# A change to a kernel

A Trainium2 kernel in raw Bass. Each change is traced through the code before it is run; then its result is given, and at the end why.

## The inputs

From the reference program:

~~~python
kernel_name = 'mk_perceiver_d2_seqx_r4_6a7776'
~~~

The reference program's inputs, by name, type and shape:

~~~text
x: float32 [16, 64, 256]
ctx_1024: float32 [16, 1024, 256]
L0_xattn_Wq: float32 [256, 16, 64]
L0_xattn_bq: float32 [16, 64]
L0_xattn_Wk: float32 [256, 16, 64]
L0_xattn_bk: float32 [16, 64]
L0_xattn_Wv: float32 [256, 16, 64]
L0_xattn_bv: float32 [16, 64]
L0_xattn_Wo: float32 [16, 64, 256]
L0_xattn_bo: float32 [256]
L0_attn_wq: float32 [256, 64]
L0_attn_bq: float32 [64]
L0_attn_wqc: float32 [64, 128]
L0_attn_bqc: float32 [128]
L0_attn_wqr: float32 [256, 128]
L0_attn_bqr: float32 [128]
L0_attn_wkv: float32 [256, 64]
L0_attn_bkv: float32 [64]
L0_attn_wkr: float32 [256, 128]
L0_attn_bkr: float32 [128]
L0_attn_wkc: float32 [64, 128]
L0_attn_bkc: float32 [128]
L0_attn_wv: float32 [64, 256]
L0_attn_bv: float32 [256]
L0_attn_wo: float32 [256, 256]
L0_attn_bo: float32 [256]
L0_ffn_theta: float32 [256, 256]
L0_ffn_phi: float32 [256, 256]
L0_ffn_theta_noise: float32 [256, 256]
L0_ffn_phi_noise: float32 [256, 256]
L1_xattn_gamma_x: float32 [256]
L1_xattn_beta_x: float32 [256]
L1_xattn_gamma_l: float32 [256]
L1_xattn_beta_l: float32 [256]
L1_xattn_Wq: float32 [256, 512]
L1_xattn_Wkv: float32 [256, 1024]
L1_xattn_Wo: float32 [512, 256]
L1_attn_Wq: float32 [256, 1024]
L1_attn_Wk: float32 [256, 1024]
L1_attn_Wv: float32 [256, 1024]
L1_attn_Wpost: float32 [1024, 256]
L1_ffn_Wr: float32 [256, 8]
L1_ffn_W1: float32 [8, 256, 1024]
L1_ffn_W2: float32 [8, 1024, 256]
~~~

## The kernel

This version passes the check below. Parts that the changes do not touch are left out, as marked.

~~~python
from contextlib import ExitStack
import numpy as np
import concourse.bass as bass
from concourse import mybir
F32 = mybir.dt.float32
BF16 = mybir.dt.bfloat16
F32R = mybir.dt.float32r
ACT = mybir.ActivationFunctionType
ALU = mybir.AluOpType
AX = mybir.AxisListType
P = 128
B, S, D = 16, 64, 256
T = B * S // P
BT = P // S
KD = D // P
CTX = 1024
KC = CTX // P
BANK = 512
PIECE = CTX // 4
# ... lines 20 to 23 left out
M4, M5 = 4, 8
KEYS = CTX + S
# ... lines 26 to 31 left out
        self.sem, self.n = sem, 0
    def next(self):
        self.n += 1
        return self.n
# ... lines 36 to 48 left out
def semaphores(nc, ctx, k):
    def signal(name):
        return ctx.enter_context(nc.semaphore(name))
# ... lines 52 to 58 left out
    k.own_dve, k.own_pool, k.var_ready, k.sd_ready = (
        signal(n) for n in ("own_dve", "own_pool", "var_ready", "sd_ready"))
    k.p_lT, k.p_q, k.p1_proj, k.p1_qbk, k.p1_S, k.p1_T, k.p1_PV, k.p1_OB, k.p1_out = (
        signal(n) for n in ("p_lT", "p_q", "p1_proj", "p1_qbk", "p1_S", "p1_T", "p1_PV", "p1_OB", "p1_out"))
    k.v1_xs, k.v1_xT, k.v1_q, k.v1_qlow, k.v1_qbk, k.v1_nb, k.v1_P, k.v1_PTlow, k.v1_u, k.v1_at, k.v1_y, k.v1_x, \
        k.v1_stats = (signal("v1_" + n) for n in ("xs", "xT", "q", "qlow", "qbk", "nb", "P", "PTlow", "u", "at", "y",
                                                  "x", "stats"))
    k.a1_qhigh, k.a1_exp, k.a1_PThigh = (signal("a1_" + n) for n in ("qhigh", "exp", "PThigh"))
    k.g_cT, k.g1_rows, k.v1_bias = signal("g_cT"), signal("g1_rows"), signal("v1_bias")
    k.v_xs, k.p_xT, k.v_xT = signal("v_xs"), signal("p_xT"), signal("v_xT")
    k.p2_c, k.p2_r, k.p2_v, k.p2_S, k.p2_T, k.p2_o, k.p2_oT, k.p2_out = (
        signal("p2_" + n) for n in ("c", "r", "v", "S", "T", "o", "oT", "out"))
    k.v2_mask, k.v2_rot, k.v2_v, k.v2_sub, k.v2_smT, k.v2_o, k.v2_oT, k.v2_x = (
        signal("v2_" + n) for n in ("mask", "rot", "v", "sub", "smT", "o", "oT", "x"))
    k.a2_c, k.a2_cc, k.a2_qk, k.a2_exp, k.a2_smT = (signal("a2_" + n) for n in ("c", "cc", "qk", "exp", "smT"))
    k.g2_km = signal("g2_km")
    k.v3_angle, k.a3_trig, k.p3_mm, k.a3_sq, k.v3_sum, k.a3_root, k.v3_x = (
        signal(n) for n in ("v3_angle", "a3_trig", "p3_mm", "a3_sq", "v3_sum", "a3_root", "v3_x"))
    k.d_g4, k.g4_made, k.g5_zero, k.v4_var, k.a4_sd, k.v4_rows = (
# ... lines 78 to 85 stand in the diff
    k.v4_lat = signal("v4_lat")
    k.v5_var, k.a5_sd, k.v5_xs, k.v5_xT, k.v5_v, k.v5_sub, k.v5_P, k.v5_smT, k.v5_x = (
        signal("v5_" + n) for n in ("var", "sd", "xs", "xT", "v", "sub", "P", "smT", "x"))
    k.p5_xT, k.p5_qkv, k.p5_S, k.p5_T, k.p5_o, k.p5_out = (
        signal("p5_" + n) for n in ("xT", "qkv", "S", "T", "o", "out"))
    k.a5_qkv, k.a5_exp, k.a5_smT, k.a5_gelu = (signal("a5_" + n) for n in ("qkv", "exp", "smT", "gelu"))
    k.v6_logit, k.v6_pick, k.v6_slots, k.v6_xe, k.v6_h, k.v6_y, k.v6_x = (
        signal("v6_" + n) for n in ("logit", "pick", "slots", "xe", "h", "y", "x"))
    k.p6_logit, k.p6_route, k.p6_xe, k.p6_H, k.p6_Y, k.p6_out = (
        signal("p6_" + n) for n in ("logit", "route", "xe", "H", "Y", "out"))
    k.a6_xe, k.a6_h, k.a6_high = (signal("a6_" + n) for n in ("xe", "h", "high"))
def storage(nc, ctx, k):
    def sb(name, shape, stack=ctx, dt=F32):
        return stack.enter_context(nc.sbuf_tensor(name, shape, dt))
# ... lines 100 to 103 left out
    k.banks = [ctx.enter_context(nc.psum_tensor(f"bank{n}", [P, 2 * BANK], F32)) for n in range(4)]
# ... lines 105 to 108 left out
    k.ident, k.ones = sb("ident", [P, P]), sb("ones", [P, P])
# ... lines 110 to 120 left out
    k.bq1, k.bk1, k.bv1 = (sb(n, [P, M1]) for n in ("bq1", "bk1", "bv1"))
    k.bo1 = sb("bo1", [P, D])
    k.mask, k.ident16 = sb("mask", [P, S], dt=BF16), sb("ident16", [P, P], dt=BF16)
    k.mean_c, k.rstd_c = sb("mean_c", [P, B * KC]), sb("rstd_c", [P, B * KC])
    with ExitStack() as tmp:
# ... lines 126 to 132 stand in the diff
        k.w_qkv2, k.b_qkv2 = sb("w_qkv2", [P, KD, P], tmp), sb("b_qkv2", [P, 1], tmp)
        k.w_c2, k.w_r2 = sb("w_c2", [P, 2, P], tmp), sb("w_r2", [P, 4, KD, P], tmp)
        k.b_c2, k.b_r2 = sb("b_c2", [P, 2], tmp), sb("b_r2", [P, 4], tmp)
        k.w_v2, k.b_v2 = sb("w_v2", [P, D], tmp), sb("b_v2", [P, D], tmp)
        k.w_o2, k.b_o2 = sb("w_o2", [P, KD, D], tmp), sb("b_o2", [P, D], tmp)
# ... lines 138 to 196 left out
    sb("weights4", [P, 4 * KD * M4 * P])
    k.w_v4, k.rope4, k.gb4 = sb("w_v4", [P, KD, M4 * P]), sb("rope4", [P, 2, CTX]), sb("gb4", [P, 4, D])
    k.w_o4 = sb("w_o4", [P, M4, D])
# ... lines 200 to 202 left out
    k.ctx_buf = [sb("ctx_buf0", [P, KC, D])]
    k.kl4, k.attn4 = sb("kl4", [P, M4, BT, S]), sb("attn4", [P, M4, P])
    k.ctx_buf.append(sb("ctx_buf1", [P, KC, D]))
    k.kcs4 = sb("kcs4", [P, 2, CTX])
    k.Wo5_last = k.kcs4[:, :, :].rearrange("p u c -> p (u c)").rearrange("p (m d) -> p m d", m=M5)
    with ExitStack() as tmp:
        k.xT4, k.lat4 = sb("xT4", [P, KD, P], tmp), two("lat4", [P, BT, D], tmp)
# ... lines 210 to 217 stand in the diff
        [k.big[:, 4096 * n:4096 * n + 2048].rearrange("p (k f) -> p k f", k=KD) for n in range(2)]
    k.w2_ring = [k.ctx_buf[0][:, :, :], k.ctx_buf[1][:, :, :]] + \
        [k.big[:, 4096 * n + 2048:4096 * n + 4096].rearrange("p (f d) -> p f d", d=D) for n in range(2)]
def bank(k, n):
    return k.banks[n // 2][:, (n % 2) * BANK:(n % 2 + 1) * BANK]
def sync_program(sp, k, g, out):
# ... lines 224 to 238 left out
    sp.dma_start(k.bo1[:, :], everywhere("L0_xattn_bo")).then_inc(k.d_w1, 16)
# ... lines 240 to 245 left out
    sp.dma_start(k.b_qkv2[0:DC, :], g["L0_attn_bq"].unsqueeze(1)).then_inc(k.d_w2, 16)
    sp.dma_start(k.b_qkv2[DC:2 * DC, :], g["L0_attn_bkv"].unsqueeze(1)).then_inc(k.d_w2, 16)
# ... lines 248 to 251 left out
    for n, (w, v) in enumerate((("L0_attn_wqr", "L0_attn_bqr"), ("L0_attn_wkr", "L0_attn_bkr"))):
        bc = g[("L0_attn_bqc", "L0_attn_bkc")[n]]
        sp.dma_start(k.b_c2[:, n:n + 1], bc.unsqueeze(1)).then_inc(k.d_w2, 16)
        sp.dma_start(k.w_r2[:, 2 * n, :, :], rows(w)).then_inc(k.d_w2, 16)
        sp.dma_start(k.b_r2[:, 2 * n:2 * n + 1], g[v].unsqueeze(1)).then_inc(k.d_w2, 16)
        for h in range(2):
            to, fro = slice(h * HF, (h + 1) * HF), slice((1 - h) * HF, (2 - h) * HF)
            sp.dma_start(k.w_r2[:, 2 * n + 1, :, to], rows(w)[:, :, fro]).then_inc(k.d_w2, 16)
            sp.dma_start(k.b_r2[to, 2 * n + 1:2 * n + 2], g[v][fro].unsqueeze(1)).then_inc(k.d_w2, 16)
# ... lines 261 to 272 left out
    sp.dma_start(k.beta4[:, :], g["beta4"]).then_inc(k.d_w4, 16)
# ... lines 274 to 277 left out
    def pieces4(b, pieces):
        for n in pieces:
            at = 4 * b + n
            if at >= 2:
                sp.wait_ge(k.g4_normed, at - 1)
            sp.dma_start(k.row4[at % 2], stats_flat[:, at * PIECE:(at + 1) * PIECE].partition_broadcast(P)
                         ).then_inc(k.d_row[at % 2], 16)
# ... lines 285 to 291 left out
    sp.dma_start(k.w_k4[:, :, :], rows("L1_xattn_Wkv")[:, :, 0:M4 * P]).then_inc(k.d_g4, 16)
    sp.dma_start(k.gamma4[:, :], g["gamma4"]).then_inc(k.d_g4, 16)
    sp.dma_start(k.w_q4[:, :, :], rows("L1_xattn_Wq")).then_inc(k.d_w4, 16)
    sp.wait_ge(k.v4_stats, 2)
# ... lines 296 to 302 left out
    sp.dma_start(k.w_v4[:, :, :], rows("L1_xattn_Wkv")[:, :, M4 * P:2 * M4 * P]).then_inc(k.d_w4, 16)
# ... lines 304 to 315 left out
    for t in range(T):
# ... lines 317 to 319 left out
        if t:
            sp.wait_ge(k.p4_A, 8 * t)
# ... lines 322 to 332 left out
        if t < T - 1:
            pieces4(2 * t + 2, range(2, 4))
            sp.wait_ge(k.p4_A, 8 * t + 4)
# ... lines 336 to 339 left out
    sp.wait_ge(k.g4_normed, 4 * B)
    sp.wait_ge(k.d_w5, 16 * 2 * T)
    sp.dma_start(k.Wq5_last, rows("L1_attn_Wq")).then_inc(k.d_w5, 16)
    sp.wait_ge(k.p4_S, 8 * T)
    sp.wait_ge(k.d_w5, 16 * (2 * T + 1))
    sp.dma_start(k.Wo5_last, Wo5_rows).then_inc(k.d_w5, 16)
    sp.wait_ge(k.p4_K, 16 * T)
# ... lines 347 to 351 left out
    sp.wait_ge(k.p4_A, 4 * B)
# ... lines 353 to 365 left out
def pool_program(pool, k):
    own = Own(k.own_pool)
    pool.memset(k.ones[:, :], 1.0).then_inc(own.sem, 1)
    own.next()
    pool.memset(k.ident[:, :], 0.0).then_inc(own.sem, 1)
# ... lines 371 to 375 left out
    def split(raw, high, low, part, cols):
        src = raw[:, part, cols]
        one = k.ones[:, 0:1].unsqueeze(2).broadcast_to(list(src.shape))
        pool.tensor_tensor(high[:, part, cols], src, one, ALU.mult).then_inc(own.sem, 1)
# ... lines 380 to 383 left out
        for kk in range(KD):
# ... lines 385 to 387 left out
    def rows(b, half):
# ... lines 389 to 391 left out
        for c in (4 * half, 4 * half + 2):
            split(k.ctx_raw[b % 2], *k.ctx_hl[b % 2], slice(c, c + 2),
                  slice(0, D)).then_inc(k.g1_rows, 1)
# ... lines 395 to 422 left out
    def columns_normed4(b):
        pool.wait_ge(k.d_ctxT[b % 2], 16 * (B // 2 + b // 2 + 1))
        for n in range(4):
            row, at = k.row4[n % 2], k.stage4[:, :, n * PIECE:(n + 1) * PIECE]
            pool.wait_ge(k.d_row[n % 2], 16 * (2 * b + n // 2 + 2 - n % 2))
            pool.tensor_tensor(at, at, row[:, 0:1, :].broadcast_to([P, KD, PIECE]), ALU.subtract).then_inc(own.sem, 1)
            pool.wait_ge(own.sem, own.next())
            pool.tensor_tensor(at, at, row[:, 1:2, :].broadcast_to([P, KD, PIECE]),
                               ALU.mult).then_inc(k.g4_normed, 1)
    def columns_low4(b):
        for hf in range(2):
            cols = slice(hf * BANK, (hf + 1) * BANK)
            for kk in range(KD):
                pool.wait_ge(k.a4_cT, 4 * b + 2 * hf + kk + 1)
# ... lines 437 to 442 left out
    for u in range(2):
        pool.memset(k.lat4[u][S:P, :, :], 0.0).then_inc(k.g4_made, 1)
        pool.wait_ge(k.g4_made, 2 * u + 1)
        pool.memset(k.probT4[u][S:P, KC, :], 0.0).then_inc(k.g4_made, 1)
# ... lines 447 to 468 left out
def scalar_program(act, k, g):
# ... lines 470 to 479 left out
    QP, TP = bank(k, 6), (bank(k, 4), bank(k, 5))
    def query_high(q):
# ... lines 482 to 484 left out
        act.activation(k.qp1[q % 2][0][:, :, :], QP.rearrange("p (k n) -> p k n", k=KD),
                       ACT.Copy).then_inc(k.a1_qhigh, 1)
    def exponentials(q, pr):
# ... lines 488 to 490 left out
        act.activation(k.prob1[pr][:, :], k.banks[pr][:, :], ACT.Exp, bias=k.nb1[pr][:, 0:1], scale=SCALE1,
                       accum_out=k.rs1[pr][:, 0:1]).then_inc(k.a1_exp, 1)
    def transposed_high(q, pr):
        for hf in range(2):
# ... lines 495 to 497 left out
            act.activation(k.probT1[0][:, hf * 4:(hf + 1) * 4, pr * P:(pr + 1) * P],
                           TP[hf].rearrange("p (c q) -> p c q", c=4), ACT.Copy).then_inc(k.a1_PThigh, 1)
# ... lines 500 to 503 left out
    def compressed(t, ps):
        act.wait_ge(k.p2_c, t + 1)
        act.activation(k.c2[:, :], ps[:, 0:P], ACT.Gelu, bias=k.b_qkv2[:, 0:1]).then_inc(k.a2_c, 1)
    def queries_keys(t, ps):
# ... lines 508 to 511 left out
        act.activation(k.kT2[:, 0, :], ps[:, P:2 * P], ACT.Gelu,
                       bias=k.b_c2[:, 1:2]).then_inc(k.a2_cc, 1)
# ... lines 514 to 516 left out
    def exponentials2(t):
        act.wait_ge(k.v2_sub, t + 1)
        act.activation(k.sm2[:, :, :], k.sm2[:, :, :], ACT.Exp, scale=1.0 / 4.0).then_inc(k.a2_exp, 1)
    def weights2(t):
        act.wait_ge(k.p2_T, 2 * t + 2)
        act.activation(k.smT2[:, 4:8, :], TP[1].rearrange("p (j q) -> p j q", j=4), ACT.Copy).then_inc(k.a2_smT, 1)
# ... lines 523 to 574 left out
    SPS, MISC, U = k.banks[1], bank(k, 6), bank(k, 7)
    def context_columns(b):
        for hf in range(2):
            cols = slice(hf * BANK, (hf + 1) * BANK)
            act.wait_ge(k.g4_normed, 4 * b + 2 * hf + 2)
            if b:
                act.wait_ge(k.p4_K, 8 * b - 1 + hf)
            else:
                act.wait_ge(k.p1_PV, 4 * B)
            for kk in range(KD):
                act.activation(k.ctxT_hl4[0][:, kk, cols], k.stage4[:, kk, cols], ACT.Copy).then_inc(k.a4_cT, 1)
    def turned_queries(t, ps):
        act.wait_ge(k.v4_q, 2 * t + 2)
        for h in range(2):
            for u in range(2):
                at, to = h * S + (1 - u) * 32, h * S + u * 32
                m = act.activation(k.q_bd4[to:to + 32, 1, :, :, h * S:(h + 1) * S],
                                   ps[at:at + 32, :].rearrange("p (m b q) -> p m b q", m=M4, b=BT), ACT.Copy,
                                   scale=1.0 - 2.0 * u)
        m.then_inc(k.a4_qkl, 1)
    def latent_keys(t, ps):
        act.wait_ge(k.p4_kl, t + 1)
        act.activation(k.kl4[:, :, :, :], ps.rearrange("p (m b q) -> p m b q", m=M4, b=BT),
                       ACT.Copy).then_inc(k.a4_qkl, 1)
    def exponentials4(q):
        p = q % 2
# ... lines 601 to 622 stand in the diff
        act.activation(k.sd[:, first:t + 1], k.sd[:, first:t + 1], ACT.Sqrt).then_inc(k.a5_sd, 1)
    def queries5(t, ps=TP):
        qz = k.qz5[:, :, :].rearrange("p m (b x) -> p m b x", x=S)[:, :, 0:3:2, :]
        act.wait_ge(k.g5_zero, 3)
        act.wait_ge(k.p5_qkv, 3 * t + 1)
        for hf in range(2):
            m = act.activation(qz[:, 4 * hf:4 * hf + 4, :, :], ps[hf].rearrange("p (m b x) -> p m b x", m=4, b=BT),
                               ACT.Copy)
        m.then_inc(k.a5_qkv, 1)
    def keys5(t, ps=TP):
# ... lines 633 to 648 left out
    def exponentials5(t):
        act.wait_ge(k.v5_sub, t + 1)
        act.activation(k.sm5[:, :, :, :], k.sm5[:, :, :, :], ACT.Exp, scale=1.0 / 8.0).then_inc(k.a5_exp, 1)
    def transposed5(t, ps=TP):
        act.wait_ge(k.p5_T, 2 * t + 2)
        act.activation(k.smT5[:, 4:8, :], ps[1].rearrange("p (m q) -> p m q", m=4), ACT.Copy).then_inc(k.a5_smT, 1)
    def averages5(t, ps=TP):
# ... lines 656 to 709 left out
    def high6(t):
        act.wait_ge(k.v_xs, 16 + t + 1)
        act.activation(k.xn_hl[0][:, t, :], k.xn[:, t, :], ACT.Copy).then_inc(k.a6_high, 1)
# ... lines 713 to 731 left out
    for kk in range(KD):
        act.wait_ge(k.p6_xe, 2 + kk + 1)
        act.activation(k.xe[:, kk, BANK:2 * BANK], bank(k, 4 + 2 * kk + 1), ACT.Copy).then_inc(k.a6_xe, 1)
    act.wait_ge(k.v6_pick, 2)
    act.activation(k.soft6[:, :, :], k.logit[:, :, :], ACT.Exp).then_inc(k.a6_high, 1)
# ... lines 737 to 743 left out
    for n in range(E):
# ... lines 745 to 747 left out
        act.activation(k.ye_hl[0][:, n, :], bank(k, 4 + n % 2)[:, 0:D], ACT.Copy).then_inc(k.a6_high, 1)
def vector_program(dve, k):
    own = Own(k.own_dve)
    TP = bank(k, 4), bank(k, 5)
# ... lines 752 to 755 left out
    QP, U = bank(k, 6), bank(k, 7)
# ... lines 757 to 768 left out
    def queries(t):
# ... lines 770 to 773 left out
        for half in range(2):
            dve.wait_ge(k.p_q, 2 * t + half + 1)
            for h in range(2):
                r = slice(h * S, (h + 1) * S)
                ps = TP[half][r, :].rearrange("p (m b q) -> p m b q", m=4, b=BT)
                bias = k.bq1[r, half * 4:(half + 1) * 4].unsqueeze(2).unsqueeze(3).broadcast_to([S, 4, BT, S])
                dve.tensor_tensor(k.q_bd1[r, half * 4:(half + 1) * 4, :, r], ps, bias, ALU.add).then_inc(k.v1_q, 1)
# ... lines 781 to 785 left out
    def bias_weights():
        for kk in range(KD):
            dve.tensor_tensor(k.prob1[kk][:, :], k.Wq1[:, kk, :], k.bk_row1, ALU.mult).then_inc(own.sem, 1)
# ... lines 789 to 791 left out
        for kk in range(KD):
# ... lines 793 to 802 left out
        ps = QP[0:S, 0:2 * BT * M1].rearrange("p (b m h) -> p b m h", b=BT, h=2)
# ... lines 804 to 811 left out
    def peak(q, pr):
        dve.wait_ge(k.p1_S, 2 * q + pr + 1)
        dve.tensor_reduce(k.mx1[pr][:, :], k.banks[pr][:, :], AX.X, ALU.max).then_inc(own.sem, 1)
# ... lines 815 to 818 left out
        dve.tensor_scalar(k.nb1[pr][:, :], k.mx1[pr][:, :], qbk, -SCALE1, ALU.add, ALU.mult).then_inc(own.sem, 1)
# ... lines 820 to 822 left out
    def weights(q, pr):
        dve.wait_ge(k.a1_exp, 2 * q + pr + 1)
        dve.reciprocal(k.ri1[pr][:, :], k.rs1[pr][:, :]).then_inc(own.sem, 1)
        dve.wait_ge(own.sem, own.next())
        dve.tensor_scalar(k.prob1[pr][:, :], k.prob1[pr][:, :], k.ri1[pr][:, 0:1], None, ALU.mult).then_inc(k.v1_P, 1)
    def transposed_low(q, pr):
        for hf in range(2):
            dve.wait_ge(k.a1_PThigh, 2 * (2 * q + pr) + hf + 1)
            at = (slice(0, P), slice(hf * 4, (hf + 1) * 4), slice(pr * P, (pr + 1) * P))
            dve.tensor_tensor(k.probT1[1][at], TP[hf].rearrange("p (c q) -> p c q", c=4), k.probT1[0][at],
                              ALU.subtract).then_inc(k.v1_PTlow, 1)
    def averaged(q):
# ... lines 835 to 837 left out
        dve.tensor_copy(k.u1[:, :, :], U.rearrange("p (k n) -> p k n", k=KD)).then_inc(k.v1_u, 1)
    def values(q):
# ... lines 840 to 843 left out
        bias = k.bv1[:, 2 * s:2 * s + 2].unsqueeze(2).broadcast_to([P, 2, S])
        dve.tensor_tensor(k.attn1[:, 2 * s:2 * s + 2, b * S:(b + 1) * S],
                          U[:, 0:2 * S].rearrange("p (r n) -> p r n", r=2), bias, ALU.add).then_inc(k.v1_at, 1)
# ... lines 847 to 863 left out
    def rows_normed(dst, t, which):
        dve.wait_ge(k.sd_ready, 2 + 2 * t + which)
        dve.reciprocal(k.rstd[:, t:t + 1], k.sd[:, t:t + 1]).then_inc(own.sem, 1)
        dve.wait_ge(own.sem, own.next())
        normed(dst, k.x, t).then_inc(k.v_xs, 1)
    def outputs(t):
        dve.wait_ge(k.p1_out, t + 1)
        dve.tensor_tensor(k.y1[:, :], U[:, 0:D], k.bo1[:, :], ALU.add).then_inc(k.v1_y, 1)
# ... lines 872 to 897 left out
    def masks():
        dve.wait_ge(k.ident_ready, 1)
        dve.tensor_copy(k.ident16[:, :], k.ident[:, :]).then_inc(own.sem, 1)
# ... lines 901 to 907 left out
    def rotated(t, ps):
        dve.wait_ge(k.p2_r, t + 1)
        for r in range(4):
            dve.scalar_tensor_tensor(k.t2[:, r, :], ps[:, r * P:(r + 1) * P], k.b_r2[:, r:r + 1],
                                     k.rope2[:, r % 2, :], ALU.add, ALU.mult).then_inc(own.sem, 1)
# ... lines 913 to 916 left out
    def values2(t, ps):
        dve.wait_ge(k.a2_cc, t + 1)
        dve.wait_ge(k.zeroed, 5)
        for h in range(2):
            for b in range(BT):
                rows = slice(b * S, (b + 1) * S)
                v, bias = (a.rearrange("p (j h e) -> p j h e", j=8, h=2)[:, :, h, :]
# ... lines 924 to 926 left out
    def peak2(t):
        ps = k.banks[2][:, :].rearrange("p (h k) -> p h k", h=H2)
        dve.wait_ge(k.p2_S, t + 1)
        dve.tensor_reduce(k.top2[:, :], ps, AX.X, ALU.max).then_inc(own.sem, 1)
# ... lines 931 to 936 left out
    def heads2(t):
        dve.wait_ge(k.p2_o, t + 1)
        parts = [TP[hf][:, 0:4 * 4 * (HD2 + 1)].rearrange("p (j h b e) -> p j h b e", j=4, h=2, b=BT) for hf in range(2)]
        for hf in range(2):
            dve.reciprocal(k.inv2[:, 4 * hf:4 * hf + 4, :, :], parts[hf][:, :, :, :, HD2]).then_inc(own.sem, 1)
# ... lines 942 to 970 left out
    def context_moments():
# ... lines 972 to 977 left out
        dve.tensor_scalar(mean, mean, 0.5, None, ALU.mult).then_inc(own.sem, 1)
        own.next()
        dve.tensor_tensor(var, var, var, ALU.mult).then_inc(own.sem, 1)
        dve.wait_ge(own.sem, own.next())
        dve.tensor_scalar(var, var, 0.25, EPS, ALU.mult, ALU.add).then_inc(own.sem, 1)
# ... lines 983 to 985 left out
        dve.scalar_tensor_tensor(var, stat[2], 1.0 / D, var, ALU.mult, ALU.add).then_inc(k.v4_var, 1)
    def context_deviations():
        dve.wait_ge(k.a4_sd, 1)
        dve.reciprocal(k.rstd_c[:, :], k.rstd_c[:, :]).then_inc(k.v4_stats, 1)
    def context_stats_rows():
        dve.wait_ge(k.p4_stats, 1)
        dve.tensor_copy(k.statsT4, QP[:, 0:2 * P].rearrange("p (n c) -> p n c", n=2)).then_inc(k.v4_stats, 1)
    def key_weights():
        dve.wait_ge(k.d_g4, 6 * 16)
        for kk in range(KD):
            gamma = k.gamma4[:, kk:kk + 1]
            dve.tensor_scalar(k.w_k4_hl[0][:, kk, :], k.w_k4[:, kk, :], gamma, None, ALU.mult).then_inc(own.sem, 1)
# ... lines 998 to 1000 left out
        m.then_inc(k.v4_const, 1)
    def rows_normed4(b, half):
        dve.wait_ge(k.d_ctx[b % 2], 16 * (B // 2 + b // 2 + 1))
        for c in range(half * KC // 2, (half + 1) * KC // 2):
            at, row = b * KC + c, k.ctx_buf[b % 2][:, c, :]
# ... lines 1006 to 1008 left out
    def rows_scaled4(b):
        dve.wait_ge(own.sem, own.n)
        for half in range(2):
            part = k.ctx_buf[b % 2][:, half * KC // 2:(half + 1) * KC // 2, :]
            dve.tensor_tensor(part, part, k.gb4[:, 0:1, :].broadcast_to([P, KC // 2, D]),
                              ALU.mult).then_inc(k.v4_rows, 1)
# ... lines 1015 to 1020 left out
    def normed4(t, src, which):
        dve.wait_ge(k.a4_sd, 1 + 2 * t + which)
        dve.reciprocal(k.rstd[:, t:t + 1], k.sd[:, t:t + 1]).then_inc(own.sem, 1)
        dve.wait_ge(own.sem, own.next())
        dve.tensor_scalar(k.xs4[:, :], src, k.mv[:, t:t + 1, 0], k.rstd[:, t:t + 1], ALU.subtract,
                          ALU.mult).then_inc(own.sem, 1)
# ... lines 1027 to 1032 left out
    def latents4_second(t):
        normed4(t, k.xs4[:, :], 2)
        dve.tensor_tensor(k.xs4[:, :], k.xs4[:, :], k.gb4[:, 2, :], ALU.mult).then_inc(own.sem, 1)
        dve.wait_ge(own.sem, own.next())
        dve.tensor_tensor(k.xs4[:, :], k.xs4[:, :], k.gb4[:, 3, :], ALU.add).then_inc(k.v4_xs, 1)
# ... lines 1038 to 1045 left out
    dve.reciprocal(k.rstd[:, 0:1], k.sd[:, 0:1]).then_inc(own.sem, 1)
# ... lines 1047 to 1054 left out
    for half in range(2):
# ... lines 1056 to 1058 left out
    for t in range(T):
        for n in range(8):
# ... lines 1061 to 1069 left out
            if t == 0 and n == 1:
                dve.wait_ge(k.sd_ready, 2)
                dve.reciprocal(k.rstd[:, 1:T], k.sd[:, 1:T]).then_inc(own.sem, 1)
# ... lines 1073 to 1143 left out
    KPS, SPS, MISC = k.banks[0], k.banks[1], bank(k, 6)
    def latents4_rows(t):
        dve.wait_ge(k.v4_xs, t + 1)
        if t >= 2:
            dve.wait_ge(k.p4_A, 8 * (t - 1))
        for b in range(BT):
            m = dve.tensor_tensor(k.lat4[t % 2][0:S, b, :], k.xs4[b * S:(b + 1) * S, :], k.gb4[b * S:(b + 1) * S, 1, :],
                                  ALU.subtract)
        m.then_inc(k.v4_lat, 1)
    def queries4(t, ps):
        dve.wait_ge(k.p_q, 2 * T + t + 1)
        for h in range(2):
            r = slice(h * S, (h + 1) * S)
            dve.tensor_copy(k.q_bd4[r, 0, :, :, r],
# ... lines 1158 to 1164 stand in the diff
        if q:
            dve.wait_ge(k.p4_S, q)
        for part in range(2):
            m = dve.scalar_tensor_tensor(k.kcs4[:, part, cols], KPS[:, cols], k.kbias4[:, m_:m_ + 1],
                                         k.rope4[:, part, cols], ALU.add, ALU.mult)
        m.then_inc(k.v4_kcs, 1)
# ... lines 1171 to 1204 stand in the diff
    def moments5(t):
        dve.wait_ge(k.v4_x, t + 1)
        dve.bn_stats(k.st6[:, t, :], k.x[:, t, :]).then_inc(own.sem, 1)
        dve.wait_ge(own.sem, own.next())
        dve.bn_aggr(k.mv[:, t, :], k.st6[:, t, :]).then_inc(own.sem, 1)
# ... lines 1210 to 1218 left out
    def rows_normed5(t):
        first = t - 1 if 1 <= t < T - 1 else t
        dve.wait_ge(k.a5_sd, t + 1)
        dve.reciprocal(k.rstd[:, first:t + 1], k.sd[:, first:t + 1]).then_inc(own.sem, 1)
# ... lines 1223 to 1239 left out
    def peak5(t, at=2):
        ps = k.banks[at][:, :].rearrange("p (h k) -> p h k", h=2 * M5)
        dve.wait_ge(k.p5_S, t + 1)
        dve.tensor_reduce(k.top5[:, :], ps, AX.X, ALU.max).then_inc(own.sem, 1)
# ... lines 1244 to 1247 left out
    def weights5(t):
        sm = k.sm5[:, :, :, :].rearrange("p m h k -> p (m h) k")
        dve.wait_ge(k.a5_exp, t + 1)
        dve.tensor_reduce(k.sum5[:, :], sm, AX.X, ALU.add).then_inc(own.sem, 1)
        dve.wait_ge(own.sem, own.next())
        dve.reciprocal(k.sum5[:, :], k.sum5[:, :]).then_inc(own.sem, 1)
        dve.wait_ge(own.sem, own.next())
        dve.tensor_tensor(sm, sm, k.sum5[:, :].unsqueeze(2).broadcast_to([P, 2 * M5, S]), ALU.mult).then_inc(k.v5_P, 1)
    def transposed5(t, ps=TP[0]):
        dve.wait_ge(k.p5_T, 2 * t + 1)
        dve.tensor_copy(k.smT5[:, 0:4, :], ps.rearrange("p (m q) -> p m q", m=4)).then_inc(k.v5_smT, 1)
    def outputs5(t, ps=TP[0]):
        dve.wait_ge(k.p5_out, t + 1)
        dve.wait_ge(own.sem, own.n)
        dve.tensor_tensor(k.x[:, t, :], k.x[:, t, :], ps[:, 0:D], ALU.add).then_inc(k.v5_x, 1)
    averaged(8 * T - 1)
    values(8 * T - 1)
    dve.wait_ge(k.d_w4, 5 * 16)
# ... lines 1266 to 1271 stand in the diff
        keys4(0, half)
    rows_normed(k.xs2[:, :], T - 1, 1)
    for t in range(T):
        for n in range(8):
            q, b, m_ = 8 * t + n, 2 * t + n // 4, n % 4
# ... lines 1277 to 1296 left out
                peak5(t - 1)
            if t == 0 and n == 7:
                outputs2(T - 1, TP[0])
            if t and n == 7:
# ... lines 1301 to 1314 stand in the diff
                latents3(T - 1, TP[0])
            if t < T - 1 and n == 1:
                latents4_columns(t + 1, TP[0])
            if t == 0 and n == 4:
# ... lines 1319 to 1361 left out
    def picked6(first, last):
# ... lines 1363 to 1366 left out
        dve.wait_ge(k.v6_logit, 1 if first == 0 else 2)
        dve.tensor_reduce(k.top6[:, tiles], k.logit[:, tiles, :], AX.X, ALU.max).then_inc(own.sem, 1)
# ... lines 1369 to 1374 left out
        dve.tensor_tensor(k.rank_in[:, tiles, :], k.hot[:, tiles, :], counts, ALU.mult).then_inc(own.sem, 1)
        dve.wait_ge(own.sem, own.next())
        dve.tensor_reduce(k.first6[:, tiles], k.rank_in[:, tiles, :], AX.X, ALU.max).then_inc(own.sem, 1)
# ... lines 1378 to 1380 left out
    def slots6(first, last, ps):
        tiles, n = slice(first, last), last - first
        dve.wait_ge(k.p6_route, 1 if first == 0 else 2)
# ... lines 1384 to 1396 left out
        dve.wait_ge(k.v6_pick, 1 if first == 0 else 2)
        dve.tensor_tensor(k.rank_in[:, tiles, :], k.rank_in[:, tiles, :], k.hot[:, tiles, :],
                          ALU.mult).then_inc(own.sem, 1)
        dve.wait_ge(own.sem, own.next())
        dve.tensor_reduce(k.rank[:, tiles], k.rank_in[:, tiles, :], AX.X, ALU.add).then_inc(own.sem, 1)
# ... lines 1402 to 1406 left out
        dve.scalar_tensor_tensor(k.slot[:, tiles], k.slot[:, tiles], float(CAP * E + 1), k.keep[:, tiles], ALU.add,
                                 ALU.mult).then_inc(own.sem, 1)
# ... lines 1409 to 1411 left out
    def selected6(half, first, last):
        cols = slice(half * BANK, (half + 1) * BANK)
        dve.wait_ge(k.d_i6, 2 * 16)
        for t in range(first, last):
            m = dve.tensor_scalar(k.select[:, t, cols], k.iota6[:, cols], k.slot[:, t:t + 1], None, ALU.is_equal)
        m.then_inc(k.v6_slots, 1)
# ... lines 1418 to 1423 stand in the diff
    for t in range(4, EARLY):
        latents6(t, bank(k, t - 4))
    outputs4(T - 1)
    moments5(T - 1)
    rows_normed5(T - 1)
    latents5(T - 1, U)
    residual5(T - 1)
    logits6(0, EARLY, MISC)
    picked6(0, EARLY)
    slots6(0, EARLY, MISC)
    for half in range(2):
# ... lines 1435 to 1445 left out
    dve.reciprocal(k.rstd[:, EARLY:T], k.sd[:, EARLY:T]).then_inc(own.sem, 1)
# ... lines 1447 to 1454 left out
    for half in range(2):
# ... lines 1456 to 1459 left out
    for kk in range(KD):
        dve.wait_ge(k.p6_xe, kk + 1)
        dve.tensor_copy(k.xe[:, kk, 0:BANK], bank(k, 4 + 2 * kk)).then_inc(k.v6_xe, 1)
# ... lines 1463 to 1484 left out
    dve.tensor_reduce(k.p_tok[:, :], k.soft6[:, :, :], AX.X, ALU.add).then_inc(own.sem, 1)
    dve.wait_ge(own.sem, own.next())
    dve.reciprocal(k.p_tok[:, :], k.p_tok[:, :]).then_inc(own.sem, 1)
# ... lines 1488 to 1492 left out
def tensor_program(pe, k):
    ident = k.ident
    def flipped(dst, src):
        for kk in range(KD):
# ... lines 1497 to 1500 left out
    QP, U, TP = bank(k, 6), bank(k, 7), (bank(k, 4), bank(k, 5))
# ... lines 1502 to 1508 left out
        for half in range(2):
# ... lines 1510 to 1536 left out
    def scores(q, pr):
# ... lines 1538 to 1543 left out
        for half in range(2):
            cols = slice(half * BANK, (half + 1) * BANK)
# ... lines 1546 to 1569 left out
        for kk in range(KD):
# ... lines 1571 to 1575 left out
    def values(q):
        s = q % 4
        pe.wait_ge(k.v1_u, q + 1)
        for pr in range(2):
            for kk in range(KD):
                for h in range(2):
                    at = (2 * s + pr) * P + h * S
# ... lines 1583 to 1595 left out
        for kk in range(KD):
# ... lines 1597 to 1609 left out
    def context_stats():
        pe.wait_ge(k.v4_stats, 1)
        pe.transpose(QP[:, 0:P], k.mean_c[:, :], ident[:, :])
        pe.transpose(QP[:, P:2 * P], k.rstd_c[:, :], ident[:, :]).then_inc(k.p4_stats, 1)
# ... lines 1614 to 1642 left out
        for kk in range(KD):
# ... lines 1644 to 1655 left out
    def latents4(t, ps):
        pe.wait_ge(k.v4_xs, t + 1)
        flipped(ps, k.xs4).then_inc(k.p_lT, 1)
# ... lines 1659 to 1666 left out
    for t in range(T):
        for n in range(8):
# ... lines 1669 to 1677 left out
            if n == 5 and t == T - 1:
                pe.wait_ge(k.v4_stats, 2)
# ... lines 1680 to 1755 left out
    KPS, SPS, MISC = k.banks[0], k.banks[1], bank(k, 6)
    def queries4(t, ps):
        pe.wait_ge(k.v4_xT, t + 1)
        for m_ in range(M4):
            for kk in range(KD):
                m = pe.matmul(ps[:, m_ * P:(m_ + 1) * P], k.w_q4[:, kk, m_ * P:(m_ + 1) * P], k.xT4[:, kk, :],
                              start=kk == 0, stop=kk == KD - 1)
        m.then_inc(k.p_q, 1)
    def key_bias(ps):
        for m_ in range(M4):
# ... lines 1766 to 1771 stand in the diff
            for kk in range(KD):
                m = pe.matmul(ps[:, m_ * P:(m_ + 1) * P], k.w_k4[:, kk, m_ * P:(m_ + 1) * P], k.xT4[:, kk, :],
                              start=kk == 0, stop=kk == KD - 1)
        m.then_inc(k.p4_kl, 1)
    def keys4(q, half):
        b, m_ = q // M4, q % M4
        if q:
            pe.wait_ge(k.v4_kcs, 2 * (q - 1) + half + 1)
        if m_ == 0:
            pe.wait_ge(k.g_cT, 4 * B + 4 * b + 2 * half + 2)
        cols = slice(half * BANK, (half + 1) * BANK)
        for kk in range(KD):
            for w, c in PASSES:
                m = pe.matmul(KPS[:, cols], k.w_k4_hl[w][:, kk, m_ * P:(m_ + 1) * P], k.ctxT_hl4[c][:, kk, cols],
                              start=kk == 0 and w + c == 0, stop=kk == KD - 1 and w == 1)
        m.then_inc(k.p4_K, 1)
    def scores4(q):
        t, b, m_ = q // 8, q // M4, q % M4
        if q % 8 == 0:
            pe.wait_ge(k.v4_q, 2 * (t + 1))
# ... lines 1792 to 1809 stand in the diff
            if c % 4 == 3:
                m.then_inc(k.p4_T, 1)
    def average4(s, kk):
        t, b = s // 4, s // 2
        if kk == 0:
            pe.wait_ge(k.v4_PT, 2 * (2 * s + 2))
            pe.wait_ge(k.a4_PT, 2 * s + 2)
            if s:
                pe.wait_ge(k.v4_at, s)
# ... lines 1819 to 1822 left out
        if kk == 1:
            pe.wait_ge(k.a4_u, 2 * s + 1)
# ... lines 1825 to 1829 left out
        m.then_inc(k.p4_A, 1)
    def values4(s):
        first = 2 * (s % 2)
        pe.wait_ge(k.a4_u, 2 * s + 2)
        for pr in range(2):
            for kk in range(KD):
                for h in range(2):
                    at = (first + pr) * P + h * S
# ... lines 1838 to 1840 left out
    def outputs4(t):
        pe.wait_ge(k.v4_at, 4 * t + 4)
        for m_ in range(M4):
# ... lines 1844 to 1854 left out
    def queries5(t, ps=TP):
# ... lines 1856 to 1858 left out
    def keys5(t, ps=TP):
# ... lines 1860 to 1866 left out
    def scores5(t, ps=TP):
# ... lines 1868 to 1875 left out
    def transposed5(t, ps=TP):
# ... lines 1877 to 1881 left out
    def averages5(t, ps=TP):
        pe.wait_ge(k.v5_v, t + 1)
        pe.wait_ge(k.a5_qkv, 3 * t + 3)
        for pair in range(M5):
            for b in range(BT):
                at = pair % 4 * P + b * S
# ... lines 1888 to 1890 left out
    def outputs5(t, ps=TP[0]):
# ... lines 1892 to 1908 left out
    pe.wait_ge(k.v4_const, 1)
    for half in range(2):
        keys4(0, half)
    pe.wait_ge(k.v4_const, 2)
    scores4(0)
    pe.wait_ge(k.g4_made, 4)
    for t in range(T):
        for n in range(8):
            q, b = 8 * t + n, 2 * t + n // 4
            if q:
                pe.wait_ge(k.v4_PT, 2 * q)
                pe.wait_ge(k.a4_PT, q)
# ... lines 1921 to 2012 left out
    pe.wait_ge(k.v4_PT, 2 * 8 * T)
    pe.wait_ge(k.a4_PT, 8 * T)
# ... lines 2015 to 2020 left out
        for kk in range(KD):
            m = pe.matmul(ps[:, 0:E], k.xT6[t % 2][:, kk, :], k.w_r6[:, kk, :], start=kk == 0, stop=kk == KD - 1)
        m.then_inc(k.p6_logit, 1)
    def ranks6(first, last, ps):
        n, flat = (last - first) * E, k.hot[:, first:last, :].rearrange("p t e -> p (t e)")
        pe.wait_ge(k.v6_pick, 1 if first == 0 else 2)
# ... lines 2027 to 2029 left out
    def gathered6(half, kk, tiles):
        for t in tiles:
# ... lines 2032 to 2034 left out
            for a in range(2):
                m = pe.matmul(bank(k, 4 + 2 * kk + half), k.xn_hl[a][:, t, kk * P:(kk + 1) * P],
                              k.select[:, t, half * BANK:(half + 1) * BANK], start=t == 0 and a == 0,
                              stop=t == T - 1 and a == 1)
        if t == T - 1:
            m.then_inc(k.p6_xe, 1)
# ... lines 2041 to 2046 stand in the diff
    pe.wait_ge(k.d_w6, 2 * 16)
    for t in range(4):
        flipped6(t, bank(k, t))
    average4(4 * T - 1, 1)
# ... lines 2051 to 2053 left out
    for t in range(2):
        logits6(t, MISC[:, t * E:(t + 1) * E])
    values4(4 * T - 1)
    for t in range(2, 4):
        logits6(t, MISC[:, t * E:(t + 1) * E])
# ... lines 2059 to 2090 left out
    for half in range(2):
        for kk in range(KD):
# ... lines 2093 to 2111 left out
    for half in range(2):
# ... lines 2113 to 2198 left out
~~~

## The check

Each version is built for the chip and then run in the instruction-level simulator with its race detector on. The run must end, and the outputs must be finite and agree with the reference within bounds. A version can fail by a data race, a semaphore race, a deadlock, NaN or inf, wrong values, a read of memory that it has not written, or a refusal by the build. The simulator fills memory that was never written with NaN and refuses most reads of bytes that still belong to an earlier tile.

## Change 1, to the kernel above

~~~diff
--- before.py
+++ after.py
@@ -78,8 +78,8 @@
         signal(n) for n in ("d_g4", "g4_made", "g5_zero", "v4_var", "a4_sd", "v4_rows"))
     k.v4_xs, k.v4_xT, k.v4_q, k.p4_kl, k.a4_qkl, k.v4_const = (
         signal(n) for n in ("v4_xs", "v4_xT", "v4_q", "p4_kl", "a4_qkl", "v4_const"))
-    k.p4_stats, k.v4_stats, k.g4_normed, k.a4_cT, k.p4_K, k.v4_kcs, k.p4_S, k.v4_nb, k.a4_exp, k.v4_P, k.p4_T, k.v4_PT, k.a4_PT = (
-        signal(n) for n in ("p4_stats", "v4_stats", "g4_normed", "a4_cT", "p4_K", "v4_kcs", "p4_S", "v4_nb", "a4_exp", "v4_P", "p4_T",
+    k.p4_stats, k.v4_stats, k.g4_normed, k.a4_cT, k.p4_K, k.v4_kcs, k.p4_S, k.v4_nb, k.a4_exp, k.v4_sums, k.p4_T, k.v4_PT, k.a4_PT = (
+        signal(n) for n in ("p4_stats", "v4_stats", "g4_normed", "a4_cT", "p4_K", "v4_kcs", "p4_S", "v4_nb", "a4_exp", "v4_sums", "p4_T",
                             "v4_PT", "a4_PT"))
     k.p4_A, k.a4_u, k.p4_V, k.v4_at, k.p4_out, k.v4_x = (
         signal(n) for n in ("p4_A", "a4_u", "p4_V", "v4_at", "p4_out", "v4_x"))
@@ -126,7 +126,9 @@
         k.q_bd1 = sb("q_bd1", [P, M1, BT, P], tmp)
     k.xn_hl = k.ye_hl = sb("xn_high", [P, T, D], dt=F32R), xn_low
     k.q_bd4 = k.q_bd1[:, :, :, :].rearrange("p (a m) b q -> p a m b q", a=2)
-    k.xs4, k.beta4, k.kbias4 = sb("xs4", [P, D]), sb("beta4", [P, KD]), sb("kbias4", [P, M4])
+    k.xs4, k.beta4, k.bias4 = sb("xs4", [P, D]), sb("beta4", [P, KD]), sb("bias4", [P, 2 * M4])
+    k.kbias4, k.vbias4 = k.bias4[:, 0:M4], k.bias4[:, M4:2 * M4]
+    k.sums4, k.inv4 = (k.bo1[:, n * P:(n + 1) * P].rearrange("p (h e) -> p h e", h=2) for n in range(2))
     k.gamma4 = sb("gamma4", [P, KD])
     k.w_r6, k.count6 = sb("w_r6", [P, KD, E]), sb("count6", [P, 2 * E])
     with ExitStack() as tmp:
@@ -210,8 +212,10 @@
         k.ctxT_hl4 = halves("ctxT4", [P, KD, CTX], tmp)
         k.prob4, k.probT4 = sb("prob4", [P, KEYS], tmp), two("probT4", [P, KC + 1, 2 * P], tmp)
         k.u4 = sb("u4", [P, KD, 2 * P], tmp)
-        few = sb("few4", [P, 2, 3, 2], tmp)
-        k.mx4, k.nb4, k.rs4 = ([few[:, u, n, :] for u in range(2)] for n in range(3))
+        few = sb("few4", [P, 10, 2], tmp)
+        k.mx4, k.mxl4, k.top4, k.other4 = (few[:, n, :] for n in range(4))
+        k.nb4, k.rs4, k.rl4 = ([few[:, 4 + 3 * u + n, :] for u in range(2)] for n in range(3))
+        k.fold4 = sb("fold4", [P, S], tmp)
     k.aT5_other = k.probT4[0][:, :, :].rearrange("p c q -> p (c q)")[:, 0:M5 * P].rearrange("p (m q) -> p m q", m=M5)
     k.select, k.xe = sb("select6", [P, T, E * CAP], dt=F32R), sb("xe6", [P, KD, E * CAP])
     k.w1_ring = [k.rope4[:, :, :], k.kcs4[:, :, :]] + \
@@ -601,22 +605,28 @@
         act.wait_ge(k.v4_nb, q + 1)
         if q:
             act.wait_ge(k.p4_T, 2 * q)
-        act.activation(k.prob4[:, 0:CTX], SPS[:, :], ACT.Exp, bias=k.nb4[p][:, 0:1], scale=SCALE4,
-                       accum_out=k.rs4[p][:, 0:1])
-        act.activation(k.prob4[:, CTX:KEYS], MISC[:, 0:S], ACT.Exp, bias=k.nb4[p][:, 0:1], scale=SCALE4,
-                       accum_out=k.rs4[p][:, 1:2]).then_inc(k.a4_exp, 1)
+        for h in range(2):
+            cols = slice(h * BANK, (h + 1) * BANK)
+            act.activation(k.prob4[:, cols], SPS[:, cols], ACT.Exp, bias=k.nb4[p][:, h:h + 1], scale=SCALE4,
+                           accum_out=k.rs4[p][:, h:h + 1])
+        for h in range(2):
+            r = slice(h * S, (h + 1) * S)
+            m = act.activation(k.prob4[r, CTX:KEYS], MISC[r, 0:S], ACT.Exp, bias=k.nb4[p][r, h:h + 1], scale=SCALE4,
+                               accum_out=k.rl4[p][r, h:h + 1])
+        m.then_inc(k.a4_exp, 1)
     def rescaled(s, kk):
         act.wait_ge(k.p4_A, 2 * s + kk + 1)
         if s:
             act.wait_ge(k.p4_V, s)
-        act.activation(k.u4[:, kk, :], U[:, kk * 2 * P:(kk + 1) * 2 * P], ACT.Identity,
-                       bias=k.beta4[:, kk:kk + 1]).then_inc(k.a4_u, 1)
+        act.activation(k.u4[:, kk, :], U[:, kk * 2 * P:(kk + 1) * 2 * P],
+                       ACT.Copy).then_inc(k.a4_u, 1)
     def transposed4(q):
         act.wait_ge(k.p4_T, 2 * q + 2)
         if q // 2 >= 2:
             act.wait_ge(k.p4_A, 2 * (q // 2) - 2)
-        act.activation(k.probT4[q // 2 % 2][:, 4:8, q % 2 * P:(q % 2 + 1) * P], TP[1].rearrange("p (c q) -> p c q", c=4),
-                       ACT.Copy).then_inc(k.a4_PT, 1)
+        cols = slice(q % 2 * P + S, (q % 2 + 1) * P)
+        act.activation(k.probT4[q // 2 % 2][:, 0:KC, cols].rearrange("p (f j) q -> p j f q", f=2),
+                       TP[1].rearrange("p (j f q) -> p j f q", j=4, f=2), ACT.Copy).then_inc(k.a4_PT, 1)
     def deviation5(t):
         act.wait_ge(k.v5_var, t + 1)
         first = t - 1 if 1 <= t < T - 1 else t
@@ -1158,7 +1168,7 @@
                             ps[r, :].rearrange("p (m b q) -> p m b q", m=M4, b=BT)).then_inc(k.v4_q, 1)
     def key_bias():
         dve.wait_ge(k.p4_kl, 1)
-        dve.tensor_copy(k.kbias4[:, :], bank(k, 3)[:, 0:M4]).then_inc(k.v4_const, 1)
+        dve.tensor_copy(k.bias4[:, :], bank(k, 3)[:, 0:2 * M4]).then_inc(k.v4_const, 1)
     def keys4(q, half):
         cols, m_ = slice(half * BANK, (half + 1) * BANK), q % M4
         dve.wait_ge(k.p4_K, 2 * q + half + 1)
@@ -1171,34 +1181,48 @@
     def peak4(q):
         p = q % 2
         dve.wait_ge(k.p4_S, q + 1)
-        dve.tensor_reduce(k.mx4[p][:, 0:1], SPS[:, :], AX.X, ALU.max)
-        dve.tensor_reduce(k.mx4[p][:, 1:2], MISC[:, 0:S], AX.X, ALU.max).then_inc(own.sem, 1)
-        dve.wait_ge(own.sem, own.next())
-        dve.tensor_scalar(k.nb4[p][:, 0:1], k.mx4[p][:, 0:1], k.mx4[p][:, 1:2], -SCALE4, ALU.max,
-                          ALU.mult).then_inc(k.v4_nb, 1)
-    def weights4(q):
+        for h in range(2):
+            r = slice(h * S, (h + 1) * S)
+            dve.tensor_reduce(k.mxl4[r, h:h + 1], MISC[r, 0:S], AX.X, ALU.max)
+        dve.tensor_reduce(k.mx4, SPS[:, :].rearrange("p (h c) -> p h c", h=2), AX.X, ALU.max).then_inc(own.sem, 1)
+        dve.wait_ge(own.sem, own.next())
+        dve.tensor_tensor(k.top4, k.mx4, k.mxl4, ALU.max).then_inc(own.sem, 1)
+        dve.wait_ge(own.sem, own.next())
+        for f in range(2):
+            m = dve.tensor_scalar(k.other4[f * S:(f + 1) * S, :], k.top4[(1 - f) * S:(2 - f) * S, :], -SCALE4, None, ALU.mult)
+        m.then_inc(own.sem, 1)
+        dve.wait_ge(own.sem, own.next())
+        dve.scalar_tensor_tensor(k.nb4[p], k.top4, -SCALE4, k.other4, ALU.mult, ALU.min).then_inc(k.v4_nb, 1)
+    def sums4(q):
         p = q % 2
         dve.wait_ge(k.a4_exp, q + 1)
-        dve.tensor_tensor(k.nb4[p][:, 1:2], k.rs4[p][:, 0:1], k.rs4[p][:, 1:2], ALU.add).then_inc(own.sem, 1)
-        dve.wait_ge(own.sem, own.next())
-        dve.reciprocal(k.nb4[p][:, 1:2], k.nb4[p][:, 1:2]).then_inc(own.sem, 1)
-        dve.wait_ge(own.sem, own.next())
-        dve.tensor_scalar(k.prob4[:, :], k.prob4[:, :], k.nb4[p][:, 1:2], None, ALU.mult).then_inc(k.v4_P, 1)
+        dve.tensor_tensor(k.sums4, k.rs4[p].unsqueeze(2).broadcast_to([P, 2, S]),
+                          k.rl4[p].unsqueeze(2).broadcast_to([P, 2, S]), ALU.add).then_inc(k.v4_sums, 1)
+    def inverse4(s):
+        dve.reciprocal(k.inv4, MISC[:, 2 * P:3 * P].rearrange("p (r n) -> p r n", r=2)).then_inc(own.sem, 1)
+        own.next()
     def transposed4(q):
         cols = slice(q % 2 * P, (q % 2 + 1) * P)
         dve.wait_ge(k.p4_T, 2 * q + 1)
         if q // 2 >= 2:
             dve.wait_ge(k.p4_A, 2 * (q // 2) - 2)
+        if q % 2 == 0 and q:
+            inverse4(q // 2 - 1)
         dve.tensor_copy(k.probT4[q // 2 % 2][0:S, KC, cols], MISC[0:S, P:2 * P]).then_inc(k.v4_PT, 1)
-        dve.tensor_copy(k.probT4[q // 2 % 2][:, 0:4, cols],
-                        TP[0].rearrange("p (c q) -> p c q", c=4)).then_inc(k.v4_PT, 1)
+        cols = slice(q % 2 * P, q % 2 * P + S)
+        dve.tensor_copy(k.probT4[q // 2 % 2][:, 0:KC, cols].rearrange("p (f j) q -> p j f q", f=2),
+                        TP[0].rearrange("p (j f q) -> p j f q", j=4, f=2)).then_inc(k.v4_PT, 1)
     def values4(s):
         t, b, first = s // 4, s // 2 % 2, 2 * (s % 2)
         dve.wait_ge(k.p4_V, s + 1)
         if t:
             dve.wait_ge(k.p4_out, t)
-        dve.tensor_copy(k.attn4[:, first:first + 2, b * S:(b + 1) * S],
-                        U[:, 0:2 * S].rearrange("p (r n) -> p r n", r=2)).then_inc(k.v4_at, 1)
+        attn = k.attn4[:, first:first + 2, b * S:(b + 1) * S]
+        dve.wait_ge(own.sem, own.n)
+        dve.tensor_tensor(attn, U[:, 0:2 * S].rearrange("p (r n) -> p r n", r=2), k.inv4, ALU.mult).then_inc(own.sem, 1)
+        dve.wait_ge(own.sem, own.next())
+        dve.tensor_tensor(attn, attn, k.vbias4[:, first:first + 2].unsqueeze(2).broadcast_to([P, 2, S]),
+                          ALU.add).then_inc(k.v4_at, 1)
     def outputs4(t):
         dve.wait_ge(k.p4_out, t + 1)
         dve.tensor_tensor(k.x[:, t, :], k.x[:, t, :], U[:, 0:D], ALU.add).then_inc(k.v4_x, 1)
@@ -1266,6 +1290,11 @@
     queries4(0, bank(k, 0))
     key_bias()
     outputs(T - 1)
+    dve.memset(k.mxl4, -3.0e38)
+    for u in range(2):
+        dve.memset(k.rl4[u], 0.0)
+    dve.tensor_tensor(k.fold4[:, :], k.ident[:, 0:S], k.ident[:, S:P], ALU.add).then_inc(own.sem, 1)
+    dve.wait_ge(own.sem, own.next())
     latents4_rows(0)
     dve.wait_ge(k.v4_const, 2)
     for half in range(2):
@@ -1301,14 +1330,13 @@
                 transposed5(t - 1)
             if q + 1 < 8 * T:
                 keys4(q + 1, 0)
+                keys4(q + 1, 1)
             if t >= 2 and n == 2:
                 moments6(t - 2).then_inc(own.sem, 1)
                 own.next()
             if t and n == 2:
                 moments5(t - 1)
-            weights4(q)
-            if q + 1 < 8 * T:
-                keys4(q + 1, 1)
+            sums4(q)
             if t == 0 and n == 0:
                 rotated(T - 1, TP[1])
             if t == 1 and n == 0:
@@ -1418,6 +1446,8 @@
     dve.wait_ge(k.g_cT, 8 * B)
     for t in range(EARLY):
         normed6(t)
+    dve.wait_ge(k.p4_A, 8 * T - 1)
+    inverse4(4 * T - 1)
     for t in range(4):
         latents6(t, bank(k, t))
     values4(4 * T - 1)
@@ -1766,6 +1796,10 @@
             for kk in range(KD):
                 pe.matmul(ps[:, m_:m_ + 1], k.w_k4[:, kk, m_ * P:(m_ + 1) * P], k.beta4[:, kk:kk + 1], start=kk == 0,
                           stop=kk == KD - 1)
+        for m_ in range(M4):
+            for kk in range(KD):
+                pe.matmul(ps[:, M4 + m_:M4 + m_ + 1], k.w_v4[:, kk, m_ * P:(m_ + 1) * P], k.beta4[:, kk:kk + 1],
+                          start=kk == 0, stop=kk == KD - 1)
     def latent_keys(t, ps):
         pe.wait_ge(k.v4_xT, t + 1)
         for m_ in range(M4):
@@ -1792,18 +1826,25 @@
             pe.wait_ge(k.a4_qkl, 2 * t + 2)
         if q:
             pe.wait_ge(k.a4_exp, q)
-        for half in range(2):
-            pe.wait_ge(k.v4_kcs, 2 * q + half + 1)
-            cols = slice(half * BANK, (half + 1) * BANK)
-            for part in range(2):
-                pe.matmul(SPS[:, cols], k.q_bd4[:, part, m_, b % 2, :], k.kcs4[:, part, cols], start=part == 0,
-                          stop=part == 1)
+        for part in range(2):
+            for half in range(2):
+                if part == 0:
+                    pe.wait_ge(k.v4_kcs, 2 * q + half + 1)
+                for h in range(2):
+                    r = slice(h * S, (h + 1) * S)
+                    pe.matmul(SPS[half * S:(half + 1) * S, h * BANK:(h + 1) * BANK], k.q_bd4[r, part, m_, b % 2, r],
+                              k.kcs4[r, part, half * BANK:(half + 1) * BANK], start=part == 0, stop=part == 1)
         if q:
             pe.wait_ge(k.v4_PT, 2 * q - 1)
+            sums4(q - 1)
         pe.matmul(MISC[:, 0:S], k.q_bd4[:, 0, m_, b % 2, :], k.kl4[:, m_, b % 2, :], start=True,
                   stop=True).then_inc(k.p4_S, 1)
+    def sums4(q):
+        pe.wait_ge(k.v4_sums, q + 1)
+        at = 2 * P + q % 2 * S
+        pe.matmul(MISC[:, at:at + S], k.sums4.rearrange("p h e -> p (h e)"), k.fold4[:, :], start=True, stop=True)
     def transposed4(q):
-        pe.wait_ge(k.v4_P, q + 1)
+        pe.wait_ge(k.a4_exp, q + 1)
         pe.transpose(MISC[0:S, P:2 * P], k.prob4[:, CTX:KEYS], ident[:, :])
         for c in range(KC):
             m = pe.transpose(TP[c // 4][:, (c % 4) * P:(c % 4 + 1) * P], k.prob4[:, c * P:(c + 1) * P], ident[:, :])
@@ -2041,6 +2082,7 @@
     pe.wait_ge(k.v4_PT, 2 * 8 * T)
     pe.wait_ge(k.a4_PT, 8 * T)
     averages5(T - 2)
+    sums4(8 * T - 1)
     average4(4 * T - 1, 0)
     pe.wait_ge(k.v4_kcs, 16 * T)
     pe.wait_ge(k.a4_exp, 8 * T)
~~~

### Trace

1. The diff, hunk by hunk.
 - Semaphore `v4_P` becomes `v4_sums`.
 - `bias4` holds `kbias4` and `vbias4`; `sums4` and `inv4` are the two 128-column halves of `bo1`.
 - `few4` becomes [P,10,2]; `fold4` [P,64] is new.
 - ACT: exponentials per head, `rescaled` without beta, and `transposed4` writing columns +64 of all eight chunks.
 - DVE: `key_bias` copies 8 columns; `peak4`, `sums4`, `inverse4`, `transposed4` and `values4` are new or altered; there are prologue memsets; `keys4(q + 1, 1)` moves ahead of `sums4`; a last `inverse4`.
 - PE: `vbias` matmuls, scores in four 64x64 tiles, a `sums4` matmul into MISC columns 256:384, `transposed4` waiting on `a4_exp`, and a last `sums4`.

2. Score layout. `SPS[half*S:(half+1)*S, h*BANK:...]` puts key half f and query n on partition 64f+n, with head h as the column block. Operands use rows `r` of head h in both `q_bd4` and `kcs4`, K=64. Do two row tiles share a bank? Row tile h=0 writes the first SPS bank, h=1 the second. Each bank and partition half gets one start matmul (part 0) and one accumulating matmul (part 1). By the Trainium skill's page on PSUM, `first_mm` clears only the bank and the quadrants written, so half 1 does not clear half 0. Closed.

3. Maximum. `mx4` is [P,2], one value per key half and head. Local rows are (h, n), so `mxl4[r, h:h+1]` is written on the diagonal blocks and the rest keeps -3.0e38 from the memset. `top4` is at least `mx4`, hence finite. `other4` takes the opposite 64 partitions times -SCALE4, and the final `ALU.min` of two negated maxima gives one bias for both key halves. Every dependent pair has an `own.sem` wait, and the last of an unincremented group carries the increment. The memsets precede the `fold4` increment and its wait.

4. Sums. `rs4[:,h]` receives a key half; `rl4[r,h]` receives local keys, with zeros elsewhere from the memset. `sums4` on DVE is [P, 2, 64]. The matmul gives out[(h,e), n] = the sum over p of sums4[p,(h,e)] times (ident[p,n] + ident[p,64+n]), which adds key halves. That is the complete denominator, repeated over e.

5. Reuse of the single `sums4` buffer. PE reads sums(q-1) inside `scores4(q)`, ahead of the matmul that raises `p4_S` to q+1. DVE `sums4(q)` waits `a4_exp` q+1, which needs `v4_nb` q+1, which needs `p4_S` q+1. For q=1, sums(0) is read before sums(1) is written. `bo1`'s earlier reader, `outputs(T - 1)`, is earlier on the same DVE queue, and the `own.sem` wait after `fold4` covers it. Closed.

6. MISC. Columns 0:64 are scores, 128:256 the transpose, 256:384 sums. For q=2, `scores4(2)` waits `v4_PT` 3, then writes sum 1 at 320:384. DVE `transposed4(2)` waits `p4_T` 5 and reads 256:384 for s=0 before its first `v4_PT` increment, to 5. PE overwrites 256:320 in `scores4(3)` after `v4_PT` >= 5. Data and bank are both ordered. A start flag on other columns clears bits, not data.

7. Transposes. Chunk c is head c//4, j=c%4, with TP columns (f q). The destination view `(f j) q -> p j f q` sends it to key chunk 4f+j. DVE takes head 0 into columns 0:64, ACT head 1 into 64:128. Their elements are disjoint, both wait on `p4_A`, and `average4` waits on both `v4_PT` and `a4_PT`. Rewriting `prob4` waits `p4_T` 2q. Correct.

8. Values. The average is unnormalised; Wv is applied, then multiplied by `inv4[(h,e), r, n]`, then Wv^T beta is added. Since the latents have beta subtracted and normalised weights add to 1, the algebra equals the old one. `values4` waits `own.n` first, covering `inverse4`. The call place of DVE `values4(s)` is left out. `average4(s + 1, 0)` needs `v4_at` s+1 and the final average mirrors iteration 8T, which suggests iteration 2s+3, between the two inverses.

9. Does `vbias` read `w_v4` before it lands? `w_v4` is on `d_w4`; DVE waits 5*16, while PE's wait before `key_bias` is left out. The printed lines do not decide it. The bias result itself is ordered by `p4_kl` 1, raised by `latent_keys`' last matmul after the bias matmuls.

10. The moved `keys4(q + 1, 1)`: can it lock? It waits for PE's second key half, which needs `v4_kcs` 2q+2, already given by `keys4(q)`. PE `transposed4(q)` no longer waits for DVE's `weights4(q)`. `scores4(q+1)` needs `v4_sums` q+1, which DVE gives without needing those scores. No cycle appears.

11. The removed `v4_P` wait carried everything DVE did before `weights4(q)`. `transposed5(t - 1)` reads TP[0] just before `keys4`, and PE `transposed4(q)` rewrites TP[0] now after `a4_exp` q+1 only. That still covers work before `peak4(q)`. The place of `peak4(q)`, and any PE wait on `v5_smT`, are in omitted lines. The suspicion stays open, with no printed line showing a race.

12. The end. PE `sums4(8T-1)` precedes `average4(4T-1, 0)`, which brings `p4_A` to 8T-1; DVE waits exactly that, then reads MISC. The first four `flipped6` stand behind the earlier `normed6`, not behind this `inverse4`, so PE is not held there. The later `logits6` into MISC uses columns from `latents6`, behind `inverse4` on DVE. `fold4` lies beyond the 40 KiB of `select6` and `xe6`, counted from the start of the same region. Growth is about 300 bytes; the total cannot be formed.

13. Weighing. Layout, arithmetic, single buffers and banks close on printed lines. The riskiest access is the sums region of MISC, closed by `pe.wait_ge(k.v4_PT, 2 * q - 1)` together with `inverse4` standing before that increment. What remains is the ordering lost with `v4_P`, a possible race on TP[0], and the unseen `w_v4` wait. The forecast is a pass.

Verdict before the run: it passes the check (chance of passing: 69 in 100).

### Result

The version passed the check. It also gave the right result on a Trainium2 chip.

## Why change 1 passed

A near version failed with a data race:

~~~text
PsumBankConflict: PSUM bank conflict (core 0): PE WRITE(bank3) and the earlier DVE READ(bank3) both use PSUM bank 6, partitions 0-31, and nothing orders them: the earlier instruction is DVE instruction #3079 and engine PE is only synchronized with DVE instructions through #3077.
Prior Instruction I-10036 : DVE Reciprocal wait:S[p4_A]>=63 out=[dt.float32@bo1_set+128:[[256, 128], [1, 128]]] in=[dt.float32@bank3_set+256:[[1024, 128], [1, 128]]]  update:S[own_dve]++1
[cut]
~~~

From that version to this one:

~~~diff
--- before.py
+++ after.py
@@ -1447,8 +1447,8 @@
     for t in range(EARLY):
         normed6(t)
+    dve.wait_ge(k.p4_A, 8 * T - 1)
+    inverse4(4 * T - 1)
     for t in range(4):
         latents6(t, bank(k, t))
-    dve.wait_ge(k.p4_A, 8 * T - 1)
-    inverse4(4 * T - 1)
     values4(4 * T - 1)
     for t in range(4, EARLY):
~~~

The weakest place is the last use of the sums columns in MISC, PSUM bank 6. Inside the loop, `inverse4` stands in `transposed4` before a `v4_PT` increment, and PE's next `sums4` sits behind `pe.wait_ge(k.v4_PT, 2 * q - 1)`. After the loop no such increment follows. PE raises `p4_A` to 8T-1 with `average4(4 * T - 1, 0)`, and later writes the same bank with `logits6(t, MISC[...])`.

`dve.wait_ge(k.p4_A, 8 * T - 1)` keeps the reciprocal behind the last sums matmul. Its place before the `latents6` loop keeps it ahead of the signals that release PE's logits. PE's own wait is in omitted lines, but the near run shows the effect. There the two lines stood after the loop, and the reciprocal, waiting for `p4_A` >= 63 (8T-1 at T=8), was DVE instruction #3079, while PE was synchronised only through #3077. A PE write to bank 6 was then unordered with that read. That this write is a logits matmul is likely, since the message does not name it.

The rule is in the message, and the Trainium skill's PSUM page agrees: guard by bank and quadrant, not by column.

The trace in hindsight. The forecast was right. Step 12 decided it: it set the logits in MISC behind `latents6`, and `latents6` behind `inverse4` on DVE, which is the order that the near version breaks. Step 6 closed the same hazard inside the loop; its values 3 and 5 recount correctly.

Step 8 inferred where DVE `values4` is called, and step 12 relied on PE's unseen wait in `logits6`. The pass leaves no race in the simulated program for the two open doubts, the `w_v4` load in step 9 and TP[0] after the lost `v4_P` wait in step 11; the lines that order them stay unprinted.

To carry over. To carry over: when a late read of a PSUM bank is moved or added, find the signal that releases another engine's next access to that bank, even at other columns, and check that it is raised by a compute instruction that the reading engine issues after the read, especially after the last loop trip.
